# A change to a kernel

A Trainium2 kernel in raw Bass. Each change is traced through the code before it is run; then its result is given, and at the end why.

## The inputs

From the reference program:

~~~python
kernel_name = 'mk_flamingo_gated_d2_seqx_r8_927d6c'
~~~

The reference program's inputs, by name, type and shape:

~~~text
x: float32 [2, 512, 128]
ctx_1024: float32 [2, 154, 128]
g_xattn: float32 [2]
g_ffn: float32 [2]
L0_xattn_Wq: float32 [128, 1024]
L0_xattn_Wk: float32 [128, 1024]
L0_xattn_Wv: float32 [128, 1024]
L0_xattn_Wo: float32 [1024, 128]
L0_xattn_bo: float32 [128]
L0_xattn_q_gamma: float32 [64]
L0_xattn_q_beta: float32 [64]
L0_xattn_k_gamma: float32 [64]
L0_xattn_k_beta: float32 [64]
L0_ffn_w_router: float32 [8, 128]
L0_ffn_w_gate: float32 [256, 128]
L0_ffn_w_down: float32 [8, 128, 256]
L1_xattn_fm_w: float32 [8, 8]
L1_xattn_fm_b: float32 [8]
L1_xattn_fc_w: float32 [128, 256]
L1_xattn_fc_b: float32 [128]
L1_ffn_Wr: float32 [128, 8]
L1_ffn_br: float32 [8]
L1_ffn_W1: float32 [8, 128, 512]
L1_ffn_b1: float32 [8, 512]
L1_ffn_W2: float32 [8, 512, 128]
L1_ffn_b2: float32 [8, 128]
~~~

## The kernel

This version passes the check below. Parts that the changes do not touch are left out, as marked.

~~~python
from contextlib import ExitStack
import numpy as np
import concourse.bass as bass
from concourse import mybir
ALU = mybir.AluOpType
ACT = mybir.ActivationFunctionType
AX = mybir.AxisListType
F32 = mybir.dt.float32
F16 = mybir.dt.float16
BF16 = mybir.dt.bfloat16
U32 = mybir.dt.uint32
P = 128
B, N, D = 2, 512, 128
M = 154
KA, KC, KCP = 128, 26, 32
KW = KA + KCP
TB = N // P
T = B * TB
NH, HD = 16, 64
G = 4
NG = NH // G
GT = B * NG
EPS = 1e-5
# ... lines 24 to 26 left out
FD = 16
R1 = 32
NB = (N * B + E1 * (P - 1)) // P
WS = 64.0
ROW = {}
# ... lines 32 to 36 left out
ROWS = _at
def build(nc, x_d, out_d, rows_d, ident_d, tri_d, ctx_d, wq_d, wk_d, wv_d, wo_d, cols_d, fmq_d,
          wgate_d, wdown_d, wrouter_d, fcw_d, wr_d, w1_d, b1_d, w2_d, b2_d):
    with ExitStack() as ctx:
        def sb(name, shape, dt=F32):
            return ctx.enter_context(nc.sbuf_tensor(name, shape, dt))
        def sem(name):
            return ctx.enter_context(nc.semaphore(name))
# ... lines 45 to 62 left out
        def row(name):
            a, b = ROW[name]
            return rows[:, a:b]
# ... lines 66 to 78 left out
        ssk = sb("ssk", [P, 3, 2 * B, NH])
        ssq = eh_flat[:, 1152:1152 + 3 * T * NH].rearrange("p (i t h) -> p i t h", i=3, t=T)
        km = work[:, 0:4096].rearrange("p (c h a d) -> p c h a d", c=2, h=NH, a=2)
        kT = sb("kT", [P, 2, B, NH, KW], F16)
        qn = work[:, 6144:8192].rearrange("p (z h d) -> p z h d", z=2, h=NH)
        qs = big[:, 5 * 2048:].rearrange("p (t h a d) -> p t h a d", t=T, h=NH, a=2)
        qT = sb("qT", [P, 3, G, N], F16)
        va_flat, vc_flat = (sb(n, [P, 2 * B * NH * HD], F16) for n in ("va", "vc"))
        va = va_flat[:].rearrange("p (v b h d) -> p v b h d", v=2, b=B, h=NH)
        mx0 = sb("mx0", [P, 2, TB, R1], F16)
        mx0T = sb("mx0T", [P, 2, N // G], F16)
        ones16 = sb("ones16", [P, R1], F16)
        onesblk = sb("onesblk", [P, P], F16)
        kf = e_flat[:, 0:2 * G * KW].rearrange("p (z h k) -> p z h k", z=2, h=G)
        vcb0 = vc_flat[:, 0:2 * GT * 2 * P].rearrange("p (v i a n) -> p v i a n", v=2, i=GT, a=2)
        o0 = work[:, 0:GT * 2 * N].rearrange("p (i a n) -> p i a n", i=GT, a=2)
        norm = big[:, 8192:10240].bitcast(F32)
        s0T = norm[:, 0:N].rearrange("p (i r) -> p i r", r=R1)
        s0R = norm[:, N:2 * N].rearrange("p (i r) -> p i r", r=R1)
        rs0 = sb("rs0", [P, N // R1])
        obo = sb("obo", [P, 2, D])
        wrt = sb("wrt", [P, 2, 8])
        b1c = sb("b1c", [P, E1, HC1])
        b2s = sb("b2s", [E1, D])
        trib = sb("trib", [P, P], BF16)
        onesb = sb("onesb", [P, P], BF16)
        wgs = sb("wgs", [P, 2, F0], F16)
        gt = sb("gt", [P, 8, T, 8])
        g1 = sb("g1", [P, 4, T])
        g8 = sb("g8", [P, 2, T, 8])
        gi = sb("gi", [P, T, 8], U32)
        maskb = sb("maskb", [P, T, 8], BF16)
        maskT = work[0:E1, 5120:6144]
        qs_flat = big[:, 5 * 2048:]
# ... lines 113 to 157 left out
        xs_d = nc.dram_tensor("sorted_tokens", (NB * P, D), F32, kind="Internal").ap()
        ys_d = nc.dram_tensor("sorted_outputs", (NB * P, D), F32, kind="Internal").ap()
        ps = ctx.enter_context(nc.psum_tensor("ps", [P, 8, 512], F32))
        dma = {n: sem("ld_" + n) for n in ("x", "rows", "ident", "tri", "ctx", "wq", "wk", "wv",
                                           "wo", "small", "wdown", "wgate", "fcw", "fmq")}
        dma_e = [sem(f"ld_expert{r}") for r in range(2)]
        s_wg = sem("ffn0_weights_split")
        s_xf = sem("ln_f32")
# ... lines 166 to 224 left out
        s_act = sem("act_chain")
# ... lines 226 to 240 left out
        s_sqr = sem("squares")
        s_ss = sem("square_sums")
        s_ry = sem("head_rsqrt")
# ... lines 244 to 250 left out
        s_kl = sem("keys_lo")
        s_qn = sem("queries_normalised")
        s_qh = sem("queries_hi")
        s_ql = sem("queries_lo")
# ... lines 255 to 271 left out
        s_o0 = sem("heads_normalised")
# ... lines 273 to 276 left out
        JOBS = (("kv", 0), ("kv", 1), ("q", 0), ("q", 1), ("q", 2), ("q", 3), ("kv", 2), ("kv", 3),
                ("q", 4), ("q", 5), ("q", 6), ("q", 7))
        NJ = len(JOBS)
        KTJOB = (3, 4, 5, 6, 9, 10, 11, 12)
        PROJ = []
        for _n in range(NJ):
            kind, i = JOBS[_n]
            PROJ.append(("k" if kind == "kv" else "q", i))
            if _n and JOBS[_n - 1][0] == "kv":
                PROJ.append(("km", JOBS[_n - 1][1]))
            if kind == "kv":
                PROJ.append(("v", i))
        def tail_values(part, b, j):
            lo = R1 * j
            return vcb0[lo:lo + KC, part, NG * b:NG * b + NG, :, lo:lo + R1]
        def tail_of(pv, j):
            return pv.rearrange("p (g j) (a d) -> p g j a d", j=G, a=2)[R1 * j:R1 * j + KC, :, j]
        def job_of(what, i):
            return JOBS.index(("q" if what == "q" else "kv", i))
        def pair(n):
            b = 2 * (n % 3)
            return ps[:, b:b + 2, :]
        def pair_of(what, i):
            return pair(PROJ.index((what, i)))
        q_stack = qs.rearrange("p t h a d -> p t h (a d)")
        def groups():
            return range(-2, GT + 1)
        def where(g, j):
            return G * g + j, g // NG, G * (g % NG) + j
        def q_bank(g, half):
            return 4 if g == 0 and half else 5
        SLOTS = (0, 1, 2, G, 3)
        SL = len(SLOTS)
        def s_bank(n):
            return 2 + n % 2
        def attention_pe(pe):
# ... lines 313 to 345 left out
            def queries_in(g, half):
                if g % NG == 0 and half == 0:
                    pe.wait_ge(s_ql, TB * (g // NG + 1))
                    pe.wait_ge(s_kl, NG * (g // NG + 1))
                if g and half:
                    pe.wait_ge(s_qea, g + 1)
# ... lines 352 to 360 left out
            def summed(g):
                pe.wait_ge(s_el, SL * (g + 1))
                if g:
                    pe.wait_ge(s_st, g)
                for part, e in enumerate((eh, el)):
                    for j in range(G):
                        pe.matmul(ps[R1 * j:R1 * j + R1, 4, :], ones16[:], e[:, g % 2, j, :], start=(part == 0), stop=False,
                                  tile_position=(0, R1 * j))
                for part, e in enumerate((eh, el)):
                    last = pe.matmul(ps[:, 4, :], onesblk[:], e[:, g % 2, G, :], start=False, stop=(part == 1))
                last.then_inc(s_pv, 1)
            def times_values(g, half):
                b = g // NG
                if g:
                    pe.wait_ge(s_o0, 2 * (g - 1) + half + 1)
                for n, (e, v) in enumerate(((eh, 0), (eh, 1), (el, 0))):
                    for j in range(G):
# ... lines 378 to 384 left out
            def projected(t, out, groups):
                for g in groups:
                    for half in range(2):
                        last = pe.matmul(out, o0[:, g, half, (t % TB) * P:(t % TB + 1) * P],
                                         wo[:, (2 * (g % NG) + half) * P:(2 * (g % NG) + half + 1) * P],
                                         start=(g % NG == 0 and half == 0), stop=(g % NG == NG - 1 and half == 1))
                return last
            for it in groups():
# ... lines 393 to 420 left out
                if it in (GT - 2, GT - 1):
                    pe.wait_ge(s_qea, GT)
                    pe.wait_ge(s_qed, GT)
                    pe.wait_ge(s_o0, 2 * NG)
                    pe.wait_ge(dma["wo"], 16)
                    for t in range(2 * (it - GT + 2), 2 * (it - GT + 2) + 2):
                        projected(t, ps[:, 5, t * P:t * P + P], range(NG)).then_inc(s_wo, 1)
            pe.wait_ge(s_mx, 2 * G * GT)
            pe.wait_ge(s_eh, SL * GT)
            pe.wait_ge(s_o0, 2 * GT - 2)
            for t in range(TB, T):
                projected(t, ps[:, t - TB, 0:D], range(NG, GT - 1))
            pe.wait_ge(s_o0, 2 * GT)
            for t in range(TB, T):
                projected(t, ps[:, t - TB, 0:D], (GT - 1,)).then_inc(s_wo, 1)
        def queries_out(eng, g, half):
            o = ps[:, q_bank(g, half), :].bitcast(F16).rearrange("p (u n) -> p u n", u=2)
            dst = qT[:, g % 3, 2 * half:2 * half + 2, :]
            eng.wait_ge(s_qt, 2 * g + half + 1)
            if half == 0:
                eng.activation(dst, o, ACT.Copy).then_inc(s_qea, 1)
            else:
                eng.tensor_copy(dst, o).then_inc(s_qed, 1)
        def maxima_to_stacks(sp, g):
            sp.wait_ge(s_mt, g + 1)
            for q in range(P // R1):
                sp.dma_start(qT[P - 1:P, g % 3, :, :].rearrange("p j (t q n) -> p (j t) q n", t=TB, q=P // R1)[:, :, q, :],
                             mx0T[R1 * q:R1 * q + G, g % 2, :].rearrange("p (t n) -> p t n", n=R1)).then_inc(s_md, 16)
        def attention_act(act):
            act.wait_ge(s_kl, GT)
            for it in groups():
                for n in range(SL):
# ... lines 453 to 456 left out
                    if it:
                        act.wait_ge(s_el, i - SL + 1)
                    act.activation(e32[:, slot, :], ps[:, s_bank(i), :], ACT.Exp).then_inc(s_e, 1)
                    if it >= 2:
                        act.wait_ge(s_pv, 3 * (it - 1))
                    act.activation(eh[:, it % 2, slot, :], ps[:, s_bank(i), :], ACT.Exp).then_inc(s_eh, 1)
                if it + 2 < GT:
                    queries_out(act, it + 2, 0)
        def attention_pool(pool, beside):
            for g in range(GT):
                for n, slot in enumerate(SLOTS):
                    pool.wait_ge(s_eh, SL * g + n + 1)
                    if g >= 2:
                        pool.wait_ge(s_pv, 3 * (g - 1))
                    pool.tensor_tensor(el[:, g % 2, slot, :], e32[:, slot, :], eh[:, g % 2, slot, :],
                                       ALU.subtract).then_inc(s_el, 1)
                beside(g)
        def attention_dve(dve, link, midway):
            def maxima(g, heads):
                for j in heads:
                    i = G * g + j
                    if j == 0 and g >= 2:
                        dve.wait_ge(s_mt, g - 1)
                    for half in range(2):
                        dve.wait_ge(s_s1, 2 * i + half + 1)
                        dve.tensor_reduce(mx0[:, g % 2, 2 * half:2 * half + 2, j],
                                          ps[:, half, 0:2 * M].rearrange("p (u m) -> p u m", u=2),
                                          AX.X, ALU.max).then_inc(s_mx, 1)
            def maxima_transposed(g):
                dve.wait_ge(s_mx, 2 * G * (g + 1))
                if g >= 2:
                    dve.wait_ge(s_md, 64 * (g - 1))
                dve.transpose(mx0T[:, g % 2, :], mx0[:, g % 2].rearrange("p t r -> p (t r)")).then_inc(s_mt, 1)
            def weighted(g):
                dve.wait_ge(s_pv, 3 * g + 1)
                if g:
                    dve.wait_ge(s_o0, 2 * g)
                dve.transpose(s0T.rearrange("p i r -> p (i r)"), ps[:, 4, :]).then_inc(s_st, 1)
                dve.wait_ge(s_st, g + 1)
                link(dve.reciprocal(rs0[:], s0T[:, :, 0]))
                link(dve.tensor_copy(s0R, rs0[:].unsqueeze(2).to_broadcast([P, N // R1, R1])))
                link(dve.transpose(s0T.rearrange("p i r -> p (i r)"), s0R.rearrange("p i r -> p (i r)")))
                for half in range(2):
                    dve.wait_ge(s_pv, 3 * g + half + 2)
                    dve.tensor_tensor(o0[:, g, half, :], ps[:, 6 + half, :], s0T.rearrange("p i r -> p (i r)"),
                                      ALU.mult).then_inc(s_o0, 1)
            dve.wait_ge(s_mz, 1)
            for it in groups():
                if 0 <= it + 1 < GT:
                    maxima(it + 1, range(1, G))
                    maxima_transposed(it + 1)
                if 0 <= it - 1 < GT:
                    weighted(it - 1)
                if it + 2 < GT:
                    queries_out(dve, it + 2, 1)
                    maxima(it + 2, (0,))
                if it == GT - 1:
                    midway()
        def z_bank(g):
            return 5 if g == 1 else 4
        def features_pe(pe):
            def query_features(g):
                if g == 0:
                    pe.wait_ge(s_xf, 5)
                if g == NG:
                    pe.wait_ge(s_xf, 6)
                if g == 2:
                    pe.wait_ge(s_fq, 1)
                if g >= 3:
                    pe.wait_ge(s_ebc, g - 2)
                pe.matmul(ps[:, z_bank(g), :], fmq[:, g % NG].rearrange("p j r -> p (j r)"),
                          xnT[:, N * (g // NG):N * (g // NG) + N], start=True, stop=True).then_inc(s_zq, 1)
            def scores_for_max(g, t):
                if t == 0:
                    pe.wait_ge(s_fq, g + 1)
                    if g == 0:
                        pe.wait_ge(s_fk, 3 * G)
                for u in range(2):
                    if g or t:
                        pe.wait_ge(s_mxb, 2 * (TB * g + t - 1) + u + 1)
                    lo, hi = 2 * R1 * u, 2 * R1 * u + 2 * R1
                    pe.matmul(ps[:, 6 + u, 0:2 * M], qT1[lo:hi, g, t * P:t * P + P], kb[lo:hi, g, 2 * u:2 * u + 2, 0:M],
                              start=True, stop=True, tile_position=(lo, 0)).then_inc(s_s1b, 1)
            def scores(g):
                pe.wait_ge(s_mdb[g % 2], 64 * (g // 2 + 1))
                for j in range(G):
                    if g:
                        pe.wait_ge(s_eb, G * (g - 1) + j + 1)
                    lo, hi = R1 * j, R1 * j + R1
                    pe.matmul(ps[:, j, :], kb[lo:hi, g, j, 0:KA], qT1[lo:hi, g, :], start=True, stop=True,
                              tile_position=(lo, 0)).then_inc(s_sb, 1)
            def scores_c(g):
                pe.wait_ge(s_kc, 1)
                if g:
                    pe.wait_ge(s_ebc, g)
                if g == GT - 2:
                    pe.wait_ge(s_x, 3)
                pe.matmul(ps[:, 4, :], kc[:, g, :], qT1[:, g, :], start=True, stop=True).then_inc(s_sbc, 1)
            def times_values(g):
                b, h = g // NG, G * (g % NG)
                if g == 0:
                    pe.wait_ge(s_fv, 10)
                    pe.wait_ge(s_vz, 5)
                else:
                    pe.wait_ge(s_ut, g)
                for j in range(G):
                    pe.wait_ge(s_eb, G * g + j + 1)
                    pe.matmul(ps[R1 * j:R1 * j + R1, 5, :], va1[:, b, h + j, :], e1[g % 2][:, j, :], start=True, stop=False,
                              tile_position=(0, R1 * j))
            def times_tail_values(g):
                pe.wait_ge(s_ebc, g + 1)
                pe.matmul(ps[:, 5, :], vcb[:, g // NG, g % NG, :], e1[g % 2][:, G, :], start=False, stop=True)\
                    .then_inc(s_u1, 1)
            def projected(t, out, groups):
                for g in groups:
                    last = pe.matmul(out, o1[:, g, (t % TB) * P:(t % TB + 1) * P], fcw[:, g % NG],
                                     start=(g % NG == 0), stop=(g % NG == NG - 1))
                return last
# ... lines 575 to 611 left out
        def maxima_to_rows(sp, g):
            sp.wait_ge(s_mtb, g + 1)
            for q in range(P // R1):
                sp.dma_start(qT1[0:P:R1, g, :].rearrange("p (t q n) -> p t q n", t=TB, q=P // R1)[:, :, q, :],
                             mxT[R1 * q:R1 * q + G, g % 2, :].rearrange("p (t n) -> p t n", t=TB)).then_inc(s_mdb[g % 2], 16)
        def features_act(act, beside):
            def query_features(g):
                act.wait_ge(s_zq, g + 1)
                act.activation(qT1[:, g, :], ps[:, z_bank(g), :], ACT.Exp, bias=fbias[:, 0:1],
                               scale=cols[:, 0:1]).then_inc(s_fq, 1)
# ... lines 622 to 648 left out
            def weighted(g):
                dve.wait_ge(s_u1, g + 1)
                dve.transpose(u1.rearrange("p i r -> p (i r)"), ps[:, 5, :]).then_inc(s_ut, 1)
                dve.wait_ge(s_ut, g + 1)
                link(dve.reciprocal(rs1[:], u1[:, :, FD]))
                link(dve.tensor_tensor(u2[:, :, 0:FD], u1[:, :, 0:FD], rs1[:].unsqueeze(2).to_broadcast([P, N // R1, FD]),
                                       ALU.mult))
                dve.transpose(o1[:, g, :], u2.rearrange("p i r -> p (i r)")).then_inc(s_o1, 1)
# ... lines 657 to 667 left out
        def ln_pe(pe, k):
            for t in range(T):
                pe.wait_ge(s_xn, T * k + t + 1)
                pe.transpose(ps[:, 6 + t // 4, (t % 4) * P:(t % 4 + 1) * P], xn[:, t, :], ident[:]).then_inc(s_xt, 1)
        def halves(ap):
            return (ap[:, 0:N], ap[:, N:2 * N])
        def ln_act(act, k):
            for u in range(2):
                act.wait_ge(s_xt, T * k + TB * (u + 1))
                act.activation(halves(xnT if k else xnT0)[u], ps[:, 6 + u, :], ACT.Copy).then_inc(s_xf, 1)
                if k == 1:
                    act.activation(halves(xh[:, 0, :])[u], ps[:, 6 + u, :], ACT.Copy).then_inc(s_xhi, 1)
        def ln_dve(dve, k):
            for u in range(2):
                dve.wait_ge(s_xhi, u + 1)
                dve.tensor_tensor(halves(xh[:, 1, :])[u], ps[:, 6 + u, :], halves(xh[:, 0, :])[u],
                                  ALU.subtract).then_inc(s_xlo, 1)
        def router_pe(pe, k):
            pe.wait_ge(dma["small"], 5 * 16)
            for t in range(T):
                if t % TB == 0:
                    pe.wait_ge(s_xf, 4 * k + 2 + t // TB + 1)
                last = pe.matmul(ps[:, 5, t * 8:t * 8 + 8], xnT[:, t * P:t * P + P], wrt[:, k, :], start=True, stop=True)
            last.then_inc(s_rt, 1)
        DVE_TILES = (1, 3, 5, 7)
        def x0_count(t):
            return sum(u not in DVE_TILES for u in range(t + 1))
        LG, EX, GA, MA, MB, KM, CO, TM = range(8)
        def wide(ap):
            return ap.unsqueeze(2).to_broadcast([P, T, 8])
        def iota():
            return rows[:, ROW["iota"][0]:ROW["iota"][1]].unsqueeze(1).to_broadcast([P, T, 8])
        def gates_dve(dve, k, link, meanwhile=None):
# ... lines 701 to 726 left out
        def gates_act(act, k):
            act.wait_ge(s_gm, k + 1)
            act.activation(gt[:, EX], gt[:, LG], ACT.Exp).then_inc(s_ge, 1)
        block = ctx.enter_context(nc.Block())
        @block.sync
        def _(sp):
# ... lines 733 to 737 left out
            ):
                sp.dma_start(dst, src).then_inc(dma[name], 16)
            for dst, src in ((cols[:], cols_d), (wrt[:, 0, :], wrouter_d), (wrt[:, 1, :], wr_d), (b1c[:], b1_d), (b2s[:], b2_d)):
                sp.dma_start(dst, src).then_inc(dma["small"], 16)
            sp.wait_ge(s_zr, 1)
            sp.dma_start(xs_d.rearrange("(b p) d -> p b d", p=P), zeros.rearrange("p (b d) -> p b d", b=NB)).then_inc(s_zs, 16)
            sp.wait_ge(s_proj, 2 * len(PROJ))
            sp.dma_start(wdf, wdown_d.rearrange("p c n -> p (c n)")).then_inc(dma["wdown"], 16)
            sp.dma_start(wgf, wgate_d).then_inc(dma["wgate"], 16)
            sp.dma_start(fmq, fmq_d).then_inc(dma["fmq"], 16)
            sp.dma_start(fcw, fcw_d).then_inc(dma["fcw"], 16)
            for g in range(GT):
                maxima_to_stacks(sp, g)
# ... lines 751 to 773 left out
        def heads(ap):
            return ap.rearrange("p (h d) -> p h d", d=HD)
        def bc(ap, shape, axis):
            return ap.unsqueeze(axis).to_broadcast(shape)
        @block.vector
        def _(dve):
            links = [0]
            reciprocals = [0]
            def link(ins, to=None):
                if to is not None:
                    reciprocals[0] += 1
                    ins.then_inc(to, 1)
                    dve.wait_ge(to, reciprocals[0])
                    return
                links[0] += 1
                ins.then_inc(s_dve, 1)
                dve.wait_ge(s_dve, links[0])
            def rsqrt_newton(y, v, t):
                link(dve.tensor_tensor(t, y, y, ALU.mult))
                link(dve.scalar_tensor_tensor(out=t, in0=t, scalar=-0.5, in1=v, op0=ALU.mult, op1=ALU.mult))
                return dve.scalar_tensor_tensor(out=y, in0=t, scalar=1.5, in1=y, op0=ALU.add, op1=ALU.mult)
            def residual(k, u):
                dve.wait_ge(s_wo, T * k + TB * (u + 1))
                dve.wait_ge(s_bo, 2 * k + 2)
                xs = x[:, TB * u:TB * u + TB, :]
                added = ps[:, 0:TB, 0:D] if u else ps[:, 5 - k, :].rearrange("p (t d) -> p t d", t=TB)
                dve.scalar_tensor_tensor(out=xs, in0=added,
                                         scalar=th[:, k:k + 1], in1=xs, op0=ALU.mult, op1=ALU.add).then_inc(s_x, 1)
                dve.wait_ge(s_x, 2 * k + u + 1)
                statistics_of(range(TB * u, TB * u + TB))
            def statistics_of(tiles, by_tile=False):
                for t in tiles:
                    if by_tile and t not in DVE_TILES:
                        dve.wait_ge(s_x0, x0_count(t))
                    i = dve.bn_stats(st[:, t, :], x[:, t, :])
                link(i)
                for t in tiles:
                    i = dve.bn_aggr(mv[:, t, :], st[:, t, :])
                if tiles[-1] == T - 1:
                    i.then_inc(s_mv, 1)
            def layernorm(k):
                dve.wait_ge(s_mv, k + 1)
                dve.tensor_scalar(lnv[:, 0, :], mv[:, :, 1], 1.0, EPS, ALU.mult, ALU.add).then_inc(s_lv, 1)
                dve.wait_ge(s_ly, k + 1)
                link(rsqrt_newton(lnv[:, 1, :], lnv[:, 0, :], lnv[:, 2, :]))
                for t in range(T):
                    dve.tensor_scalar(xn[:, t, :], x[:, t, :], mv[:, t, 0:1], lnv[:, 1, t:t + 1],
                                      ALU.subtract, ALU.mult).then_inc(s_xn, 1)
            def minus_means(w, i):
                link(dve.tensor_reduce(hmean[:, i, :], heads(w), AX.X, ALU.add, negate=True))
                return dve.tensor_scalar(hmean[:, i, :], hmean[:, i, :], 1.0 / HD, None, ALU.mult)
            dve.wait_ge(dma["wk"], 16)
            link(minus_means(wk, 0))
            dve.tensor_tensor(heads(wk), heads(wk), bc(hmean[:, 0, :], [P, NH, HD], 2), ALU.add).then_inc(s_wc, 1)
            dve.wait_ge(dma["rows"], 16)
            s = HD ** -0.5
            a, c, tmp, beta, beta2 = (co[:, i, :] for i in range(5))
            L = HD - 1
            dve.scalar_tensor_tensor(out=a, in0=row("gk"), scalar=s, in1=row("gq"), op0=ALU.mult, op1=ALU.mult)
            dve.scalar_tensor_tensor(out=c, in0=row("gk"), scalar=s, in1=row("bq"), op0=ALU.mult, op1=ALU.mult)
            dve.scalar_tensor_tensor(out=beta, in0=row("bk"), scalar=s, in1=row("gq"), op0=ALU.mult, op1=ALU.mult)
            link(dve.scalar_tensor_tensor(out=tmp, in0=row("bk"), scalar=s, in1=row("bq"), op0=ALU.mult, op1=ALU.mult))
            link(dve.tensor_scalar(beta[:, 0:L], beta[:, 0:L], beta[:, L:HD], None, ALU.subtract))
            link(dve.tensor_reduce(beta[:, L:HD], tmp, AX.X, ALU.add))
            dve.tensor_copy(beta2[:, 0:L], beta[:, 0:L])
            dve.memset(beta2[:, L:HD], -1.0).then_inc(s_beta, 1)
            dve.wait_ge(s_wc, 1)
            wkc = heads(sq[:, 1, :])
            link(dve.tensor_tensor(wkc, heads(wk), bc(c, [P, NH, HD], 1), ALU.mult))
            link(dve.tensor_reduce(hmean[:, 0, :], wkc, AX.X, ALU.add))
            dve.wait_ge(s_betaT, 1)
            dve.tensor_copy(coc[:], ps[:, 6, 0:1]).then_inc(s_coc, 1)
            dve.wait_ge(s_wkm, 2)
            dve.tensor_copy(heads(wkm)[:, :, L], hmean[:, 0, :]).then_inc(s_wkm, 1)
            def counted(ins):
                links[0] += 1
                ins.then_inc(s_dve, 1)
                return links[0]
            def statistics(n):
                now, behind = n < NJ, 0 <= n - 1 < NJ
                if now:
                    kind, i = JOBS[n]
                    dst = ssk[:, 0, i, :] if kind == "kv" else ssq[:, 0, i, :]
                if behind:
                    kind, i = JOBS[n - 1]
                    v, y, t = ((ssk if kind == "kv" else ssq)[:, slot, i, :] for slot in range(3))
                def summed(half):
                    dve.wait_ge(s_sqr, 2 * n + half + 1)
                    hs = slice(half * NH // 2, (half + 1) * NH // 2)
                    return dve.tensor_reduce(dst[:, hs], heads(sq[:, n % 2, :])[:, hs, :], AX.X, ALU.add)
                if now:
                    summed(0)
                if behind:
                    dve.wait_ge(s_ry, n)
                    squared = counted(dve.tensor_tensor(t, y, y, ALU.mult))
                if now:
                    sums = counted(summed(1))
                if behind:
                    dve.wait_ge(s_dve, squared)
                    scaled = counted(dve.scalar_tensor_tensor(out=t, in0=t, scalar=-0.5, in1=v, op0=ALU.mult,
                                                              op1=ALU.mult))
                if now:
                    dve.wait_ge(s_dve, sums)
                    dve.tensor_scalar(dst, dst, 1.0 / HD, EPS, ALU.mult, ALU.add).then_inc(s_ss, 1)
                if behind:
                    dve.wait_ge(s_dve, scaled)
                    link(dve.scalar_tensor_tensor(out=y, in0=t, scalar=1.5, in1=y, op0=ALU.add, op1=ALU.mult))
            def normalised(n):
                kind, i = JOBS[n]
                if kind == "kv":
                    if i == 2:
                        dve.wait_ge(s_kt, NG)
                    for half in range(2):
                        hs = slice(half * NH // 2, (half + 1) * NH // 2)
                        dve.wait_ge(s_proj, 2 * PROJ.index(("km", i)) + half + 1)
                        dve.tensor_tensor(km[:, i % 2, hs, 0, :], heads(pair_of("km", i)[:, half, :]),
                                          bc(ssk[:, 1, i, hs], [P, NH // 2, HD], 2), ALU.mult).then_inc(s_km, 1)
                else:
                    if i >= 2:
                        dve.wait_ge(s_qh, i - 1)
                        dve.wait_ge(s_ql, i - 1)
                    for half in range(2):
                        hs = slice(half * NH // 2, (half + 1) * NH // 2)
                        dve.tensor_tensor(qn[:, i % 2, hs, :], heads(pair_of("q", i)[:, half, :]),
                                          bc(ssq[:, 1, i, hs], [P, NH // 2, HD], 2), ALU.mult).then_inc(s_qn, 1)
            for n in range(NJ + 2):
                statistics(n)
                if n == 0:
                    dve.wait_ge(dma["wq"], 16)
                    minus_means(wq, 1).then_inc(s_wc, 1)
                if 0 <= n - 1 < NJ:
                    normalised(n - 1)
                if n < NJ and JOBS[n][0] == "kv":
                    c = JOBS[n][1]
                    dve.wait_ge(s_vh, c + 1)
                    pv = pair_of("v", c).rearrange("p a (h d) -> p (a h) d", d=HD)
                    if c % 2:
                        for j in range(G):
                            last = dve.tensor_tensor(tail_values(1, c // 2, j), tail_of(pv, j), tail_values(0, c // 2, j),
                                                     ALU.subtract)
                    else:
                        last = dve.tensor_tensor(va[:, 1, c // 2], pv, va[:, 0, c // 2], ALU.subtract)
                    last.then_inc(s_vl, 1)
                if n == 0:
                    dve.wait_ge(dma["x"], 16)
                    statistics_of(range(T))
                    layernorm(0)
            attention_dve(dve, link, lambda: residual(0, 0))
            residual(0, 1)
            layernorm(1)
            ln_dve(dve, 1)
            def hidden_lo(c):
                dve.wait_ge(s_h0, c + 1)
                dve.tensor_tensor(hh0[:, c, 1, :], hs[:, c, :], hh0[:, c, 0, :], ALU.subtract).then_inc(s_l0, 1)
            hidden_lo(0)
            gates_dve(dve, 0, link, lambda: hidden_lo(1))
            dve.wait_ge(s_cum, 1)
            cum = ps[:, 4, 0:T * 8].rearrange("p (t e) -> p t e", t=T)
            link(dve.scalar_tensor_tensor(out=gt[:, KM], in0=cum, scalar=float(CAP), in1=gt[:, MA],
                                          op0=ALU.is_le, op1=ALU.mult))
            link(dve.tensor_tensor(gt[:, KM], gt[:, KM], gt[:, GA], ALU.mult))
# ... lines 935 to 939 left out
            for t in range(T):
# ... lines 941 to 949 left out
                if t == 0:
                    dve.wait_ge(dma["small"], 5 * 16)
                    for i in range(2):
                        last = dve.scalar_tensor_tensor(out=fbias[:, i:i + 1], in0=cols[:, 0:1], scalar=cols[:, 1:2],
# ... lines 954 to 968 left out
            NBL, FIRST, BASE, END = range(4)
            def w8(ap, axis):
                return ap.unsqueeze(axis).to_broadcast([P, 8, 8])
            link(dve.tensor_tensor(e88[:], w8(total, 2), w8(row("k128"), 1), ALU.is_gt))
            link(dve.tensor_reduce(e8[:, NBL], e88[:], AX.X, ALU.add))
            link(dve.tensor_tensor(e88[:], w8(e8[:, NBL], 1), row("before").rearrange("p (a b) -> p a b", a=8), ALU.mult))
# ... lines 975 to 986 left out
            link(dve.tensor_tensor(boh[:], row("iota").unsqueeze(1).to_broadcast([P, NB, E1]),
                                   bexp[:, 1].unsqueeze(2).to_broadcast([P, NB, E1]), ALU.is_equal))
            dve.wait_ge(dma["small"], 5 * 16)
            for c in range(HC1):
                last = dve.tensor_tensor(b1w[:, :, c, :], boh[:], b1c[:, :, c].unsqueeze(1).to_broadcast([P, NB, E1]), ALU.mult)
# ... lines 992 to 997 left out
            def tokens_lo(q):
                b0, b1 = 4 * q, min(4 * q + 4, NB)
                dve.wait_ge(s_bh, q + 1)
                dve.tensor_tensor(xsT[:, 1, b0 * P:b1 * P], ps[:, 6 + q % 2, 0:(b1 - b0) * P], xsT[:, 0, b0 * P:b1 * P],
                                  ALU.subtract).then_inc(s_bl, 1)
            for q in range(3):
                tokens_lo(q)
# ... lines 1005 to 1027 left out
        def _(pool):
            pool.memset(qs[:, :, :, 0, HD - 1:HD], 1.0).then_inc(s_ones, 1)
            pool.memset(qs[:, :, :, 1, HD - 1:HD], 0.0).then_inc(s_ones, 1)
            pool.memset(vc_flat[:].bitcast(F32), 0.0).then_inc(s_vz0, 1)
            pool.memset(zeros, 0.0).then_inc(s_zr, 1)
            def cast(dst, src):
                return pool.tensor_scalar(dst, src, 1.0, 0.0, ALU.mult, ALU.add)
            pool.wait_ge(dma["ident"], 16)
            cast(ident16[:], ident[:]).then_inc(s_cst, 1)
            cast(identb[:], ident[:]).then_inc(s_cst, 1)
            pool.wait_ge(s_wc, 1)
            pool.wait_ge(s_beta, 1)
            pool.tensor_tensor(heads(wkm), heads(wk), bc(co[:, 0, :], [P, NH, HD], 1), ALU.mult).then_inc(s_wkm, 1)
            pool.wait_ge(s_wkm, 1)
            pool.tensor_tensor(heads(wkm)[:, :, 0:HD - 1], heads(wkm)[:, :, 0:HD - 1],
                               heads(wkm)[:, :, HD - 1:HD].to_broadcast([P, NH, HD - 1]),
                               ALU.subtract).then_inc(s_wkm, 1)
            pool.wait_ge(dma["tri"], 16)
            cast(trib[:], tri).then_inc(s_cst, 1)
            pool.memset(onesb[:], 1.0).then_inc(s_cst, 1)
# ... lines 1048 to 1052 left out
                pool.memset(onesblk[R1 * j:R1 * j + KC, R1 * j:R1 * j + R1], 1.0).then_inc(s_vz0, 1)
                pool.wait_ge(s_vz0, 4 + j)
            pool.wait_ge(s_wc, 2)
            pool.tensor_tensor(heads(wq), heads(wq), bc(hmean[:, 1, :], [P, NH, HD], 2), ALU.add).then_inc(s_wc, 1)
            pool.memset(km[:, :, :, 1, HD - 1:HD], 0.0).then_inc(s_ones, 1)
            for n in range(NJ + 2):
                if 0 <= n - 1 < NJ and JOBS[n - 1][0] == "kv":
                    c = JOBS[n - 1][1]
                    pool.wait_ge(s_km, 2 * (c + 1))
                    if c == 2:
                        pool.wait_ge(s_kt, NG)
                    cast(km[:, c % 2, :, 1, 0:HD - 1], km[:, c % 2, :, 0, 0:HD - 1]).then_inc(s_km2, 1)
                if 0 <= n - 2 < NJ and JOBS[n - 2][0] == "q":
                    t = JOBS[n - 2][1]
                    pool.wait_ge(s_qh, t + 1)
                    pool.tensor_tensor(qs[:, t, :, 1, 0:HD - 1], qn[:, t % 2, :, 0:HD - 1],
                                       qs[:, t, :, 0, 0:HD - 1], ALU.subtract).then_inc(s_ql, 1)
                if n in KTJOB:
                    g = KTJOB.index(n)
                    pool.wait_ge(s_kf, g + 1)
                    b, h = g // NG, G * (g % NG)
                    pool.wait_ge(s_kh, g + 1)
                    pool.tensor_tensor(kT[:, 1, b, h:h + G, :], kf[:, g % 2, :, :], kT[:, 0, b, h:h + G, :],
                                       ALU.subtract).then_inc(s_kl, 1)
            def beside0(g):
                if g == 3:
                    pool.wait_ge(s_tanh, 1)
                    pool.wait_ge(s_xn, T)
                    pool.tensor_scalar(obo[:, 0, :], row("bo"), th[:, 0:1], 0.0, ALU.mult, ALU.add).then_inc(s_bo, 1)
                    pool.wait_ge(s_bo, 1)
                    pool.tensor_tensor(x[:], x[:], obo[:, 0, :].unsqueeze(1).to_broadcast([P, T, D]),
                                       ALU.add).then_inc(s_bo, 1)
            attention_pool(pool, beside0)
            links = [0]
            def link(ins):
                links[0] += 1
                ins.then_inc(s_pool, 1)
                pool.wait_ge(s_pool, links[0])
            pool.wait_ge(dma["wgate"], 16)
            pool.wait_ge(dma["wdown"], 16)
            pool.wait_ge(s_qt, 2 * GT)
            wd_hi, wd_lo = (wds[:, w].rearrange("p c n -> p (c n)") for w in range(2))
            for w, hi, lo in ((wgf, wgs[:, 0, :], wgs[:, 1, :]), (wdf, wd_hi, wd_lo)):
                pool.tensor_scalar(hi, w, WS, 0.0, ALU.mult, ALU.add)
                link(pool.tensor_scalar(w, w, WS, 0.0, ALU.mult, ALU.add))
                pool.tensor_tensor(lo, w, hi, ALU.subtract).then_inc(s_wg, 1)
            pool.wait_ge(s_pv, 3 * GT)
            link(pool.memset(kb.rearrange("p i j k -> p (i j k)"), 0.0))
# ... lines 1101 to 1119 left out
            pool.wait_ge(s_bo, 3)
            pool.tensor_tensor(x[:], x[:], obo[:, 1, :].unsqueeze(1).to_broadcast([P, T, D]), ALU.add).then_inc(s_bo, 1)
            def weights_lo(e):
                pool.wait_ge(s_wh, e + 1)
                for v in range(2):
                    pool.tensor_tensor(w1s[:, e, 1, 512 * v:512 * v + 512], w1f[:, e % 2, v, :],
                                       w1s[:, e, 0, 512 * v:512 * v + 512], ALU.subtract).then_inc(s_wl, 1)
            for e in range(E1):
                weights_lo(e)
# ... lines 1129 to 1144 left out
        def _(act):
            links = [0]
            def link(ins):
                links[0] += 1
                ins.then_inc(s_act, 1)
                act.wait_ge(s_act, links[0])
            def rsqrt_first(y, v):
                link(act.activation(y, v, ACT.Ln))
                return act.activation(y, y, ACT.Exp, scale=-0.5)
            act.preload_act_table(ACT.Tanh)
            act.wait_ge(dma["rows"], 16)
            act.activation(th[:], rows[:, ROW["gx"][0]:ROW["gf"][1]], ACT.Tanh).then_inc(s_tanh, 1)
            act.preload_act_table_set("natural_log_exp_and_others")
            for n in range(NJ + 2):
                if n < NJ:
                    kind, i = JOBS[n]
                    what = "k" if kind == "kv" else "q"
                    if n >= 2:
                        act.wait_ge(s_ss, n - 1)
                    for half in range(2):
                        act.wait_ge(s_proj, 2 * PROJ.index((what, i)) + half + 1)
                        act.activation(sq[:, n % 2, half * 512:half * 512 + 512], pair_of(what, i)[:, half, :],
                                       ACT.Square).then_inc(s_sqr, 1)
                if 0 <= n - 1 < NJ:
                    kind, i = JOBS[n - 1]
                    act.wait_ge(s_ss, n)
                    st_ = ssk if kind == "kv" else ssq
                    rsqrt_first(st_[:, 1, i, :], st_[:, 0, i, :]).then_inc(s_ry, 1)
                if n < NJ and JOBS[n][0] == "kv":
                    c = JOBS[n][1]
                    act.wait_ge(s_proj, 2 * (PROJ.index(("v", c)) + 1))
                    pv = pair_of("v", c).rearrange("p a (h d) -> p (a h) d", d=HD)
                    if c % 2:
                        act.wait_ge(s_vz0, 1)
                        for j in range(G):
                            last = act.activation(tail_values(0, c // 2, j), tail_of(pv, j), ACT.Copy)
                    else:
                        last = act.activation(va[:, 0, c // 2], pv, ACT.Copy)
                    last.then_inc(s_vh, 1)
                if n == 0:
                    act.wait_ge(s_lv, 1)
                    rsqrt_first(lnv[:, 1, :], lnv[:, 0, :]).then_inc(s_ly, 1)
                if n == 1:
                    ln_act(act, 0)
                if 0 <= n - 2 < NJ and JOBS[n - 2][0] == "q":
                    t = JOBS[n - 2][1]
                    act.wait_ge(s_qn, 2 * (t + 1))
                    act.activation(qs[:, t, :, 0, 0:HD - 1], qn[:, t % 2, :, 0:HD - 1], ACT.Copy).then_inc(s_qh, 1)
                if n in KTJOB:
                    g = KTJOB.index(n)
                    act.wait_ge(s_coc, 1)
                    act.wait_ge(s_kt, g + 1)
                    if g >= 2:
                        act.wait_ge(s_kl, g - 1)
                    act.activation(kf[:, g % 2, :, :].rearrange("p (a h) k -> p a (h k)", a=2),
                                   ps[:, 6:8, 0:2 * KW], ACT.Identity, bias=coc[:]).then_inc(s_kf, 1)
                    act.wait_ge(s_kf, g + 1)
                    b, h = g // NG, G * (g % NG)
                    if g == 0:
                        act.wait_ge(s_zs, 16)
                    act.activation(kT[:, 0, b, h:h + G, :], kf[:, g % 2, :, :], ACT.Copy).then_inc(s_kh, 1)
            attention_act(act)
            def layernorm(k):
                act.wait_ge(s_lv, k + 1)
                rsqrt_first(lnv[:, 1, :], lnv[:, 0, :]).then_inc(s_ly, 1)
                ln_act(act, k)
            layernorm(1)
# ... lines 1212 to 1222 left out
            def key_features(r):
                i0, i1 = 3 * r, min(3 * r + 3, GT)
                act.wait_ge(s_zk, r + 1)
                for j in range(G):
                    lo, hi = R1 * j, R1 * j + R1
                    act.activation(kb[lo:hi, i0:i1, j, 0:M],
                                   ps[lo:hi, 6 + r % 2, 0:(i1 - i0) * M].rearrange("p (i m) -> p i m", m=M), ACT.Exp,
                                   bias=fbias[lo:hi, 1:2], scale=cols[lo:hi, 0:1]).then_inc(s_fk, 1)
# ... lines 1231 to 1244 left out
            def weights_hi(e):
                act.wait_ge(dma_e[e % 2], 32 * (e // 2 + 1))
                act.activation(w1s[:, e, 0, :], w1f[:, e % 2].rearrange("p v n -> p (v n)"), ACT.Copy).then_inc(s_wh, 1)
# ... lines 1248 to 1251 left out
            def tokens_hi(q):
                b0, b1 = 4 * q, min(4 * q + 4, NB)
                act.wait_ge(s_bt, q + 1)
                act.activation(xsT[:, 0, b0 * P:b1 * P], ps[:, 6 + q % 2, 0:(b1 - b0) * P], ACT.Copy).then_inc(s_bh, 1)
# ... lines 1256 to 1268 left out
        def _(pe):
            pe.wait_ge(dma["ident"], 16)
            pe.wait_ge(s_beta, 1)
            pe.transpose(ps[:, 6, 0:P], co[:, 3:5, :].rearrange("p a d -> p (a d)"), ident[:]).then_inc(s_betaT, 1)
            def project(n, x, w):
                for half in range(2):
                    banks_free(n - 3, half)
                    pe.matmul(pair(n)[:, half, :], x, w[:, half * 512:half * 512 + 512], start=True, stop=True)\
                        .then_inc(s_proj, 1)
# ... lines 1278 to 1291 left out
            def banks_free(n, half):
                if n < 0:
                    return
                what, i = PROJ[n]
                if what == "k":
                    pe.wait_ge(s_sqr, 2 * job_of(what, i) + half + 1)
                elif what == "km":
                    pe.wait_ge(s_km, 2 * i + half + 1)
                elif what == "v":
                    pe.wait_ge(s_vl, i + 1)
                else:
                    pe.wait_ge(s_qn, 2 * i + half + 1)
# ... lines 1304 to 1332 left out
            HILO = ((0, 0), (0, 1), (1, 0))
# ... lines 1334 to 1357 left out
            def key_features(r):
                if r == 2:
                    pe.wait_ge(s_fk, G)
                for n, i in enumerate(range(3 * r, min(3 * r + 3, GT))):
                    last = pe.matmul(ps[:, 6 + r % 2, n * M:n * M + M], fmq[:, i % NG].rearrange("p j r -> p (j r)"),
                                     ctx2[:, 2 * P * (i // NG):2 * P * (i // NG) + M], start=True, stop=True)
                last.then_inc(s_zk, 1)
# ... lines 1365 to 1400 left out
            def block_in(q):
                pe.wait_ge(s_xl[q], 16)
                if q >= 2:
                    pe.wait_ge(s_bl, q - 1)
                for b in range(4 * q, min(4 * q + 4, NB)):
                    last = pe.transpose(ps[:, 6 + q % 2, (b % 4) * P:(b % 4 + 1) * P], xs_rows[:, b, :], ident[:])
                last.then_inc(s_bt, 1)
            def block_hidden(b):
                if b >= 2:
                    pe.wait_ge(s_h1, HC1 * (b - 1))
                for c in range(HC1):
                    for i, (v, a) in enumerate(HILO):
                        w = w1s[:, bass.ds(expert[b], 1), v, c * P:(c + 1) * P].rearrange("p a n -> p (a n)")
                        last = pe.matmul(ps[:, b % 2, c * P:(c + 1) * P], w, xsT[:, a, b * P:(b + 1) * P],
                                         start=(i == 0), stop=(i == 2))
                last.then_inc(s_h1p, 1)
            def block_output(b):
                pe.wait_ge(s_h1l, b + 1)
                if b >= 2:
                    pe.wait_ge(s_ye, b - 1)
                y = ps[:, 2 + b % 2, 0:2 * D].rearrange("p (v n) -> p v n", v=2)
                for c in range(HC1):
                    w = w1s[:, bass.ds(expert[b], 1), :, 512 + c * P:512 + (c + 1) * P].rearrange("p a v n -> p (a v) n")
                    for a in ((0, 1) if c == 0 else (1, 0)):
                        last = pe.matmul(y[:, 0:2 - a, :], hT[:, b % 4, a, c * P:(c + 1) * P], w[:, 0:2 - a, :],
                                         start=(c == 0 and a == 0), stop=(c == HC1 - 1 and a == 0))
                last.then_inc(s_y1, 1)
# ... lines 1428 to 1446 left out
NAMES = ("rows", "ident", "tri", "ctx", "wq", "wk", "wv", "wo", "cols", "fmq", "wgate", "wdown", "wrouter",
         "fcw", "wr", "w1", "b1", "w2", "b2")
def laid_out(i):
    f = {k: np.asarray(v) for k, v in i.items()}
    row = np.zeros((1, ROWS), np.float32)
    for name, v in (("bo", f["L0_xattn_bo"]), ("gq", f["L0_xattn_q_gamma"]), ("bq", f["L0_xattn_q_beta"]),
                    ("gk", f["L0_xattn_k_gamma"]), ("bk", f["L0_xattn_k_beta"]), ("gx", f["g_xattn"]),
                    ("gf", f["g_ffn"]), ("fmb", np.tile(f["L1_xattn_fm_b"], NH)), ("fcb", f["L1_xattn_fc_b"]),
# ... lines 1455 to 1470 left out
    cols[:, FD:R1, 1] = np.tile(f["L1_xattn_fm_b"], 2)
# ... lines 1472 to 1483 left out
def kernel(**inputs):
    from concourse import bacc
    from concourse.bass_utils import run_bass_kernel_spmd
    nc = bacc.Bacc("TRN2", target_bir_lowering=False, num_devices=1)
    arrays = {k: np.ascontiguousarray(v) for k, v in laid_out(inputs).items()}
    aps = {k: nc.dram_tensor(k + "_in", v.shape, mybir.dt.from_np(v.dtype), kind="ExternalInput").ap()
           for k, v in arrays.items()}
    out = nc.dram_tensor("out", (B * N, D), F32, kind="ExternalOutput").ap()
    build(nc, aps["x"], out, *[aps[k] for k in NAMES])
    r = run_bass_kernel_spmd(nc, [{k + "_in": v for k, v in arrays.items()}], core_ids=[0])
    return r.results[0]["out"].reshape(B, N, D)
~~~

## The check

Each version is built for the chip and then run in the instruction-level simulator with its race detector on. The run must end, and the outputs must be finite and agree with the reference within bounds. A version can fail by a data race, a semaphore race, a deadlock, NaN or inf, wrong values, a read of memory that it has not written, or a refusal by the build. The simulator fills memory that was never written with NaN and refuses most reads of bytes that still belong to an earlier tile.

## Change 1, to the kernel above

~~~diff
--- before.py
+++ after.py
@@ -93,8 +93,7 @@
         vcb0 = vc_flat[:, 0:2 * GT * 2 * P].rearrange("p (v i a n) -> p v i a n", v=2, i=GT, a=2)
         o0 = work[:, 0:GT * 2 * N].rearrange("p (i a n) -> p i a n", i=GT, a=2)
         norm = big[:, 8192:10240].bitcast(F32)
-        s0T = norm[:, 0:N].rearrange("p (i r) -> p i r", r=R1)
-        s0R = norm[:, N:2 * N].rearrange("p (i r) -> p i r", r=R1)
+        s0T, s0R = norm[:, 0:N].rearrange("p (i r) -> p i r", r=R1), norm[:, N:2 * N]
         rs0 = sb("rs0", [P, N // R1])
         obo = sb("obo", [P, 2, D])
         wrt = sb("wrt", [P, 2, 8])
@@ -293,6 +292,17 @@
             return pv.rearrange("p (g j) (a d) -> p g j a d", j=G, a=2)[R1 * j:R1 * j + KC, :, j]
         def job_of(what, i):
             return JOBS.index(("q" if what == "q" else "kv", i))
+        def mean_square(n):
+            if n < 2:
+                return ssk[:, 0, n, :]
+            return ps[:, 6, 384 + 32 * (n % 2):400 + 32 * (n % 2)]
+        def newton(n):
+            if n < 2:
+                return ssk[:, 2, n, :]
+            return ps[:, 6, 400 + 32 * (n % 2):416 + 32 * (n % 2)]
+        def head_rsqrt(n):
+            kind, i = JOBS[n]
+            return (ssk if kind == "kv" else ssq)[:, 1, i, :]
         def pair(n):
             b = 2 * (n % 3)
             return ps[:, b:b + 2, :]
@@ -494,12 +504,10 @@
                 dve.transpose(s0T.rearrange("p i r -> p (i r)"), ps[:, 4, :]).then_inc(s_st, 1)
                 dve.wait_ge(s_st, g + 1)
                 link(dve.reciprocal(rs0[:], s0T[:, :, 0]))
-                link(dve.tensor_copy(s0R, rs0[:].unsqueeze(2).to_broadcast([P, N // R1, R1])))
-                link(dve.transpose(s0T.rearrange("p i r -> p (i r)"), s0R.rearrange("p i r -> p (i r)")))
+                link(dve.transpose(s0R, rs0[:].unsqueeze(2).to_broadcast([P, N // R1, R1])))
                 for half in range(2):
                     dve.wait_ge(s_pv, 3 * g + half + 2)
-                    dve.tensor_tensor(o0[:, g, half, :], ps[:, 6 + half, :], s0T.rearrange("p i r -> p (i r)"),
-                                      ALU.mult).then_inc(s_o0, 1)
+                    dve.tensor_tensor(o0[:, g, half, :], ps[:, 6 + half, :], s0R, ALU.mult).then_inc(s_o0, 1)
             dve.wait_ge(s_mz, 1)
             for it in groups():
                 if 0 <= it + 1 < GT:
@@ -851,12 +859,12 @@
                 return links[0]
             def statistics(n):
                 now, behind = n < NJ, 0 <= n - 1 < NJ
+                if n == 2:
+                    dve.wait_ge(s_xf, 2)
                 if now:
-                    kind, i = JOBS[n]
-                    dst = ssk[:, 0, i, :] if kind == "kv" else ssq[:, 0, i, :]
+                    dst = mean_square(n)
                 if behind:
-                    kind, i = JOBS[n - 1]
-                    v, y, t = ((ssk if kind == "kv" else ssq)[:, slot, i, :] for slot in range(3))
+                    v, y, t = mean_square(n - 1), head_rsqrt(n - 1), newton(n - 1)
                 def summed(half):
                     dve.wait_ge(s_sqr, 2 * n + half + 1)
                     hs = slice(half * NH // 2, (half + 1) * NH // 2)
@@ -865,12 +873,12 @@
                     summed(0)
                 if behind:
                     dve.wait_ge(s_ry, n)
-                    squared = counted(dve.tensor_tensor(t, y, y, ALU.mult))
+                    squared = counted(dve.tensor_tensor(t, v, y, ALU.mult))
                 if now:
                     sums = counted(summed(1))
                 if behind:
                     dve.wait_ge(s_dve, squared)
-                    scaled = counted(dve.scalar_tensor_tensor(out=t, in0=t, scalar=-0.5, in1=v, op0=ALU.mult,
+                    scaled = counted(dve.scalar_tensor_tensor(out=t, in0=t, scalar=-0.5, in1=y, op0=ALU.mult,
                                                               op1=ALU.mult))
                 if now:
                     dve.wait_ge(s_dve, sums)
@@ -1168,8 +1176,7 @@
                 if 0 <= n - 1 < NJ:
                     kind, i = JOBS[n - 1]
                     act.wait_ge(s_ss, n)
-                    st_ = ssk if kind == "kv" else ssq
-                    rsqrt_first(st_[:, 1, i, :], st_[:, 0, i, :]).then_inc(s_ry, 1)
+                    rsqrt_first(head_rsqrt(n - 1), mean_square(n - 1)).then_inc(s_ry, 1)
                 if n < NJ and JOBS[n][0] == "kv":
                     c = JOBS[n][1]
                     act.wait_ge(s_proj, 2 * (PROJ.index(("v", c)) + 1))
~~~

### Trace

1. The hunks in the diff's order.
- Views: `s0R` becomes the flat `norm[:, N:2 * N]`; `s0T` keeps its bytes.
- New helpers: `mean_square(n)` and `newton(n)` give `ssk` slots for n < 2. From n = 2 on they give columns of PSUM bank 6: 384..399 and 400..415 for even n, 416..431 and 432..447 for odd n. `head_rsqrt(n)` stays in `ssk`/`ssq` slot 1.
- `weighted` in `attention_dve`: a copy and a transpose become one transpose from the broadcast `rs0` into `s0R`. The two multiplies read `s0R`.
- `statistics`: a wait `s_xf >= 2` at n == 2, then the new operands, and the Newton product in another order.
- ACT: `rsqrt_first(head_rsqrt(n - 1), mean_square(n - 1))`.

2. Does `weighted` still produce the same factors? Before, `s0R[p, i, r] = rs0[p, i]` was stored and transposed in 32×32 blocks into `s0T`. Now the transpose reads `rs0[:].unsqueeze(2).to_broadcast([P, N // R1, R1])`, 16 blocks of 32 equal columns. Output partition 32a + r, column 32i + c receives rs0[32a + c, i], as before. Input and output both count 512 elements per partition. The input is 3-D with a last step of 0 and the output is 2-D; the printed code shows no rule on that, and the Trainium skill does not say, so a small build risk stays.

3. Is `s0R` overwritten while still read? Group g begins with `if g: dve.wait_ge(s_o0, 2 * g)`, which covers both multiplies of group g - 1. Within a group, `link(dve.transpose(s0R, ...))` waits for the transpose before the multiplies. The reciprocal is linked too, so `rs0` is ready. For g = 0, 1 and 7 the waits are 0 (none), 2 and 14, and the counts fit. `s0R` occupies bytes already given to `norm`, so no space is added.

4. Is the new Newton arithmetic right? `t = v * y`, then `t = t * -0.5 * y`, giving -0.5·v·y², then `y = (t + 1.5) * y`. That equals the old result up to rounding. Each instruction has one PSUM tensor input: (v PSUM, y SBUF), (t PSUM, y SBUF), (t PSUM, y SBUF). F32 outputs to PSUM are legal for the Vector engine, and so is the ACT read of `mean_square`.

5. Can the added wait hang? At n = 2 DVE waits for both halves of `ln_act(act, 0)`, which ACT reaches at its n == 1. ACT needs before that `s_ss >= 1` (DVE n = 0), `s_ly` work, `s_proj` up to v1 and `s_xt`. PROJ begins k0, v0, k1, km0, v1, q0, km1. v1 has index 4 and waits through `banks_free(1)` for v0, that is `s_vl >= 1`, which DVE gives at n = 0. `s_xn` comes from `layernorm(0)` at n = 0. No cycle appears.

6. Are the new bytes safe against their own reuse? At n = 4, slot 384 is rewritten by `summed(0)`. Its previous reader on ACT is the Ln of job 2; `statistics(3)` waited for `s_ry >= 3`, which follows that Ln. DVE's own reads of that slot had ended before the linked last product of `statistics(3)`. For n = 2, the LayerNorm data in bank 6 were read before `s_xf` reached 2. After the last job, n = 11, `statistics(12)` ends with a link; `normalised(11)` follows, and ACT must meet `s_qn >= 16` before `attention_act`. The Exps that the attention's value products need therefore come later. By bytes the columns hold.

7. Who else uses bank 6 while jobs 2 to 11 run? ACT's key step is
`act.activation(kf[...], ps[:, 6:8, 0:2 * KW], ACT.Identity, bias=coc[:])`.
KW = 128 + 32 = 160, so it reads columns 0..319 of banks 6 and 7, all partitions. `KTJOB` places it at n = 3, 4, 5, 6, 9, 10, 11, 12. The columns do not meet 384..447, but the bank and the partitions do. The Trainium skill's PSUM page says that two engines on one bank × quadrant collide whatever the addresses, a ScalarE read against a VectorE access included, and that hardware does not arbitrate.

8. Does any semaphore separate these two? Take n = 4. ACT does the Squares of job 4, then `act.wait_ge(s_ss, 4)`, the Ln and Exp of job 3 with `s_ry` to 4, then the `kf` read. DVE in `statistics(4)` waits `s_ry >= 4` and issues `tensor_tensor(t, v, y)`, with t at bank 6 columns 432..447 and v at 416..431. Both become ready on the same event. The `kf` read waits only for `s_coc`, `s_kt` and, from g = 2, `s_kl`; the DVE product does not wait for `s_kf`. Nothing orders them.

9. Is there an earlier case? At n = 3, DVE's `summed(0)` waits for `s_sqr >= 7` and writes `mean_square(3)`, bank 6 columns 416 on. ACT raises `s_sqr` to 7 with the first half-Square of job 3, does the second half, then runs `ACT.Ln` on `mean_square(2)`, bank 6 columns 384..399. DVE's write and ACT's read have no wait between them in either direction: ACT's `s_ss >= 3` covers job 2 only, and DVE's `s_ry` wait comes after `summed(0)`. Different bytes, same bank, two engines.

10. And the PE? The key transposes that raise `s_kt` fill the bank that ACT reads in step 7; `keys_transposed` is left out, so its waits cannot be listed. On DVE's side, `statistics` contains no `s_kt` wait; the only printed one is `dve.wait_ge(s_kt, NG)` in `normalised` for i = 2, at job 6. A DVE access of bank 6 at n = 3 to 5 is therefore not held behind the transposes that ACT reads at the same n.

11. Does the older code already let two engines share a bank? The Square and the DVE multiply on a pair are separated by `s_ss` and `s_ry`; the two halves lie in separate banks. The v copies go through `s_vh`; `ln_dve` waits `s_xhi`. Before the change the statistics lay in SBUF, where no such rule applies.

12. Weighing. Arithmetic, operand legality, byte reuse and waiting hold. The fault met first is the unordered sharing of bank 6, at n = 3 between DVE's `summed(0)` and ACT's Ln, then at n = 3 to 5 between DVE and the `kf` read. It follows from printed lines, and the check counts a PSUM bank conflict as a data race. What remains open is whether the detector judges disjoint columns by bank; the 3-D transpose operand is the lesser risk. The forecast is a data race.

Verdict before the run: it fails with a data race (chance of passing: 35 in 100).

### Result

The version failed with a data race.

~~~text
PsumBankConflict: PSUM bank conflict (core 0): Activation READ(ps) and the earlier DVE WRITE(ps) both use PSUM bank 6, partitions 0-31, and nothing orders them: the earlier instruction is DVE instruction #70 and engine Activation is only synchronized with DVE instructions through #66.
Prior Instruction I-311 : DVE TensorReduce wait:S[squares]>=7 out=[dt.float32@ps_set+3488:[[4096, 128], [1, 8]]] in=[dt.float32@work_set+5120:[[8192, 128], [64, 8], [1, 64]]] op=AluOpType.add axis=AxisListType.X 
Current Instruction I-1783 : ACT Activation wait:S[square_sums]>=3 out=[dt.float32@eh_set+1280:[[2560, 128], [1, 16]]] in=[dt.float32@ps_set+3456:[[4096, 128], [1, 16]], 0, 1, 0] func=ActivationFunctionType.Ln  update:S[act_chain]++1
~~~

## Why change 1 failed

Another version passed the same check. Against the failing version (the hunks that bear on the fault; 4 others are left out):

~~~diff
--- before.py
+++ after.py
@@ -292,17 +292,6 @@
             return pv.rearrange("p (g j) (a d) -> p g j a d", j=G, a=2)[R1 * j:R1 * j + KC, :, j]
         def job_of(what, i):
             return JOBS.index(("q" if what == "q" else "kv", i))
-        def mean_square(n):
-            if n < 2:
-                return ssk[:, 0, n, :]
-            return ps[:, 6, 384 + 32 * (n % 2):400 + 32 * (n % 2)]
-        def newton(n):
-            if n < 2:
-                return ssk[:, 2, n, :]
-            return ps[:, 6, 400 + 32 * (n % 2):416 + 32 * (n % 2)]
-        def head_rsqrt(n):
-            kind, i = JOBS[n]
-            return (ssk if kind == "kv" else ssq)[:, 1, i, :]
         def pair(n):
             b = 2 * (n % 3)
             return ps[:, b:b + 2, :]
@@ -859,12 +850,12 @@
                 return links[0]
             def statistics(n):
                 now, behind = n < NJ, 0 <= n - 1 < NJ
-                if n == 2:
-                    dve.wait_ge(s_xf, 2)
                 if now:
-                    dst = mean_square(n)
+                    kind, i = JOBS[n]
+                    dst = ssk[:, 0, i, :] if kind == "kv" else ssq[:, 0, i, :]
                 if behind:
-                    v, y, t = mean_square(n - 1), head_rsqrt(n - 1), newton(n - 1)
+                    kind, i = JOBS[n - 1]
+                    v, y, t = ((ssk if kind == "kv" else ssq)[:, slot, i, :] for slot in range(3))
                 def summed(half):
                     dve.wait_ge(s_sqr, 2 * n + half + 1)
                     hs = slice(half * NH // 2, (half + 1) * NH // 2)
@@ -1176,7 +1169,8 @@
                 if 0 <= n - 1 < NJ:
                     kind, i = JOBS[n - 1]
                     act.wait_ge(s_ss, n)
-                    rsqrt_first(head_rsqrt(n - 1), mean_square(n - 1)).then_inc(s_ry, 1)
+                    st_ = ssk if kind == "kv" else ssq
+                    rsqrt_first(st_[:, 1, i, :], st_[:, 0, i, :]).then_inc(s_ry, 1)
                 if n < NJ and JOBS[n][0] == "kv":
                     c = JOBS[n][1]
                     act.wait_ge(s_proj, 2 * (PROJ.index(("v", c)) + 1))
~~~

The failing version put `mean_square(n)` for n ≥ 2 in PSUM bank 6. At n = 3, DVE's `summed(0)` waits for `s_sqr >= 7`, which ACT's first half-Square of job 3 raises, and writes `mean_square(3)`. That is I-311: offset 3488 = 6·512 + 416. ACT does the second half, then runs `ACT.Ln` on `mean_square(2)`: I-1783, offset 3456 = 6·512 + 384. Its wait `square_sums >= 3` covers only job 2's sums, and DVE's `s_ry >= 3` wait comes after `summed(0)`, so neither side waits for the other.

The columns differ. The deciding rule, from the message and the Trainium skill's PSUM page, is that two engines may not share a bank and quadrant unordered, even at disjoint columns.

The repair deletes the three helpers, takes `dst` and `v, y, t` from `ssk`/`ssq` again, and gives ACT `st_[:, 0, i, :]`. The statistics are back in SBUF, so the shared bank is gone: a cure. The same two accesses stood unordered in the passing kernel, protected by the separate SBUF slots of each job.

A chip can be harmed: that page says a ScalarE read against a VectorE write on one bank × quadrant raises `PSUM_COLLISION` and mostly returns wrong read data. Whether the two accesses overlap in time was not run.

The trace in hindsight. The forecast was right. Step 9 decided it and names the exact pair.

Step 8 is false in "Both become ready on the same event" and "waits only for `s_coc`, `s_kt`": at n = 4 ACT first waits `s_qn >= 2` and copies job 2's queries, then waits `s_kt >= 2`. The `s_qn` increments come from `normalised(2)`, before `statistics(4)`, so they do not order the pair.

The result settles step 12's doubt: the detector judges by bank. The build did not refuse the broadcast transpose doubted in step 2, since this version was built and run as far as the race; the printed hunks do not show whether the passing version keeps it. The second fault, the `kf` read against DVE, was not run to; the passing version lacks it, its statistics being in SBUF. Step 10 rested on the left-out `keys_transposed` and said so.

To carry over. When a change moves small statistics from SBUF into spare columns of a PSUM bank, list every engine's access to that bank and find the wait between each unordered pair; disjoint columns do not protect.
